# Kernel tail shared between the Vector and GpSimd engines: deeper row ring for the expert sums, rescheduled shared-FFN steps, and earlier expert counts

A Trainium2 kernel in raw Bass, reviewed for correctness before it was run.

## The reference

~~~python
import numpy as np
import jax
import jax.numpy as jnp
def _softmax(x, axis=-1):
    return jax.nn.softmax(x, axis=axis)
def _gelu(x):
    return jax.nn.gelu(x, approximate=True)
def _silu(x):
    return jax.nn.silu(x)
def _sigmoid(x):
    return jax.nn.sigmoid(x)
def _layernorm(x, axis=-1, eps=1e-05):
    m = jnp.mean(x, axis=axis, keepdims=True)
    v = jnp.var(x, axis=axis, keepdims=True)
    return (x - m) / jnp.sqrt(v + eps)
def _scatter_add(tgt, idx, src, axis=0):
    return tgt.at[idx].add(src)
def _segment_sum(src, seg, n):
    return jax.ops.segment_sum(src, seg, n)
kernel_name = 'mk_xattn_ffn_d1_seqx_r4_3f4de5'
def setup_inputs(seed: int=0):
    np.random.seed(seed)
    _w = jnp.asarray
    def _rec_inputs():
        import jax
        import jax.numpy as jnp
        _rk = jax.random.key(seed)
        x = -1.394e-06 + 0.9999 * jax.random.normal(jax.random.fold_in(_rk, 1), (4, 512, 256), jnp.float32)
        _lenS = 512 - jax.random.randint(jax.random.fold_in(_rk, 7), (4,), 0, max(1, 512 // 4) + 1, jnp.int32)
        _lenS2 = 512 - jax.random.randint(jax.random.fold_in(_rk, 8), (4,), 0, max(1, 512 // 4) + 1, jnp.int32)
        _ctx_1024P = jax.random.normal(jax.random.fold_in(_rk, 11), (4, 16, 256), jnp.float32)
        _ctx_1024c = jax.random.dirichlet(jax.random.fold_in(_rk, 511), 0.3 * jnp.ones((16,), jnp.float32), (4, 512))
        _ctx_1024t = jnp.einsum('bsk,bkd->bsd', _ctx_1024c, _ctx_1024P)
        _ctx_1024t = _ctx_1024t * jax.lax.rsqrt(jnp.mean(jnp.square(_ctx_1024t)) + 1e-12) * 0.953939
        ctx_1024 = -0.000292821 + 1.00034 * (_ctx_1024t + 0.3 * jax.random.normal(jax.random.fold_in(_rk, 611), (4, 512, 256), jnp.float32))
        return (x, ctx_1024)
    x, ctx_1024 = _rec_inputs()
    def _L0_xattn_setup():
        import jax, jax.numpy as jnp
        import numpy as np
        D_MODEL = 256
        N_HEAD = 16
        HEAD_DIM = D_MODEL // N_HEAD
        key = jax.random.key(seed)
        ks = jax.random.split(key, 9)
        B, T = (2, 512)
        s = 0.02
        return {'k': jax.random.normal(ks[0], (B, T, D_MODEL), jnp.float32), 'q': jax.random.normal(ks[1], (B, T, D_MODEL), jnp.float32), 'v': jax.random.normal(ks[2], (B, T, D_MODEL), jnp.float32), 'Wk': jax.random.normal(ks[3], (D_MODEL, D_MODEL), jnp.float32) * s, 'bk': jnp.zeros((D_MODEL,), jnp.float32), 'Wq': jax.random.normal(ks[4], (D_MODEL, D_MODEL), jnp.float32) * s, 'bq': jnp.zeros((D_MODEL,), jnp.float32), 'Wc': jax.random.normal(ks[5], (D_MODEL, D_MODEL), jnp.float32) * s, 'bc': jnp.zeros((D_MODEL,), jnp.float32)}
    _L0_xattn_all = _L0_xattn_setup()
    _L0_xattn_in = {k: v for k, v in _L0_xattn_all.items() if k in ('Wk', 'bk', 'Wq', 'bq', 'Wc', 'bc')}
    del _L0_xattn_all
    def _L0_ffn_setup():
        import jax, jax.numpy as jnp
        import numpy as np
        TOPK = 4
        key = jax.random.key(seed)
        ks = jax.random.split(key, 9)
        B, T, D = (4, 512, 256)
        E, H = (32, 128)
        HS = H * TOPK
        s = lambda k, shape, fan: jax.random.normal(k, shape, dtype=jnp.float32) / np.sqrt(fan)
        return {'x': jax.random.normal(ks[0], (B, T, D), dtype=jnp.float32), 'router_w': s(ks[1], (E, D), D), 'router_bias': jnp.zeros((E,), dtype=jnp.float32), 'gate_w': s(ks[2], (E, H, D), D), 'up_w': s(ks[3], (E, H, D), D), 'down_w': s(ks[4], (E, D, H), H), 'sgate_w': s(ks[5], (HS, D), D), 'sup_w': s(ks[6], (HS, D), D), 'sdown_w': s(ks[7], (D, HS), HS)}
    _L0_ffn_all = _L0_ffn_setup()
    _L0_ffn_in = {k: v for k, v in _L0_ffn_all.items() if k in ('router_w', 'router_bias', 'gate_w', 'up_w', 'down_w', 'sgate_w', 'sup_w', 'sdown_w')}
    del _L0_ffn_all
    return {'x': x, 'ctx_1024': ctx_1024, 'L0_xattn_Wk': _L0_xattn_in['Wk'], 'L0_xattn_bk': _L0_xattn_in['bk'], 'L0_xattn_Wq': _L0_xattn_in['Wq'], 'L0_xattn_bq': _L0_xattn_in['bq'], 'L0_xattn_Wc': _L0_xattn_in['Wc'], 'L0_xattn_bc': _L0_xattn_in['bc'], 'L0_ffn_router_w': _L0_ffn_in['router_w'], 'L0_ffn_router_bias': _L0_ffn_in['router_bias'], 'L0_ffn_gate_w': _L0_ffn_in['gate_w'], 'L0_ffn_up_w': _L0_ffn_in['up_w'], 'L0_ffn_down_w': _L0_ffn_in['down_w'], 'L0_ffn_sgate_w': _L0_ffn_in['sgate_w'], 'L0_ffn_sup_w': _L0_ffn_in['sup_w'], 'L0_ffn_sdown_w': _L0_ffn_in['sdown_w']}
def reference(x, ctx_1024, L0_xattn_Wk, L0_xattn_bk, L0_xattn_Wq, L0_xattn_bq, L0_xattn_Wc, L0_xattn_bc, L0_ffn_router_w, L0_ffn_router_bias, L0_ffn_gate_w, L0_ffn_up_w, L0_ffn_down_w, L0_ffn_sgate_w, L0_ffn_sup_w, L0_ffn_sdown_w):
    import jax
    import jax.numpy as jnp
    def _L0_xattn_ref(k, q, v, Wk, bk, Wq, bq, Wc, bc):
        import jax, jax.numpy as jnp
        import numpy as np
        D_MODEL = 256
        N_HEAD = 16
        HEAD_DIM = D_MODEL // N_HEAD
        B, T_v, C = v.shape
        T_q = q.shape[1]
        H, hd = (N_HEAD, C // N_HEAD)
        kp = k @ Wk.T + bk
        qp = q @ Wq.T + bq
        kh = kp.reshape(B, T_v, H, hd).transpose(0, 2, 1, 3)
        qh = qp.reshape(B, T_q, H, hd).transpose(0, 2, 1, 3)
        vh = v.reshape(B, T_v, H, hd).transpose(0, 2, 1, 3)
        scale = 1.0 / jnp.sqrt(jnp.asarray(hd, kh.dtype))
        att = jnp.einsum('bhqd,bhkd->bhqk', qh, kh) * scale
        att = jax.nn.softmax(att, axis=-1)
        y = jnp.einsum('bhqk,bhkd->bhqd', att, vh)
        y = y.transpose(0, 2, 1, 3).reshape(B, T_q, C)
        return y @ Wc.T + bc
    def _L0_ffn_ref(x, router_w, router_bias, gate_w, up_w, down_w, sgate_w, sup_w, sdown_w):
        import jax, jax.numpy as jnp
        import numpy as np
        TOPK = 4
        B, T, D = x.shape
        flat = x.reshape(B * T, D)
        logits = flat.astype(jnp.float32) @ router_w.T + router_bias
        scores = jax.nn.softmax(logits, axis=-1)
        topk_scores, topk_idx = jax.lax.top_k(scores, TOPK)
        topk_scores = topk_scores / jnp.clip(topk_scores.sum(axis=-1, keepdims=True), 1e-12, None)
        h = jax.nn.silu(jnp.einsum('nd,ehd->neh', flat, gate_w)) * jnp.einsum('nd,ehd->neh', flat, up_w)
        expert_out = jnp.einsum('neh,edh->ned', h, down_w)
        sel = jnp.take_along_axis(expert_out, topk_idx[:, :, None], axis=1)
        out = (sel * topk_scores.astype(flat.dtype)[:, :, None]).sum(axis=1)
        out = out + jax.nn.silu(flat @ sgate_w.T) * (flat @ sup_w.T) @ sdown_w.T
        return out.reshape(B, T, D)
    x = x + _L0_xattn_ref(ctx_1024, _layernorm(x, axis=-1), ctx_1024, L0_xattn_Wk, L0_xattn_bk, L0_xattn_Wq, L0_xattn_bq, L0_xattn_Wc, L0_xattn_bc)
    x = x + _L0_ffn_ref(_layernorm(x, axis=-1), L0_ffn_router_w, L0_ffn_router_bias, L0_ffn_gate_w, L0_ffn_up_w, L0_ffn_down_w, L0_ffn_sgate_w, L0_ffn_sup_w, L0_ffn_sdown_w)
    return x
_drawn_inputs = setup_inputs
def setup_inputs(seed=0):
    import zlib
    import numpy as np
    out = dict(_drawn_inputs(seed))
    spreads = {'L0_xattn_bk': (0.0, 0.8),
     'L0_xattn_bq': (0.0, 0.795),
     'L0_xattn_bc': (0.0, 0.1),
     'L0_ffn_router_bias': (0.0, 0.1)}
    factors = {'L0_xattn_Wk': 3.637, 'L0_xattn_Wq': 3.538}
    for name, (base, spread) in spreads.items():
        noise = np.random.default_rng([zlib.crc32(name.encode()), seed]).standard_normal(out[name].shape)
        drawn = base * np.exp(spread * noise) if base else spread * noise
        out[name] = jnp.asarray(drawn.astype(out[name].dtype))
    for name, factor in factors.items():
        out[name] = (out[name] * factor).astype(out[name].dtype)
    return out
~~~

## The kernel before

This version passed the check below.

Parts that the change does not touch are left out, as marked.

~~~python
from contextlib import ExitStack
import concourse.bass as bass
from concourse import mybir
ALU = mybir.AluOpType
ACT = mybir.ActivationFunctionType
AX = mybir.AxisListType
F32 = mybir.dt.float32
BF16 = mybir.dt.bfloat16
I32 = mybir.dt.int32
U32 = mybir.dt.uint32
P = 128
B, T, D = 4, 512, 256
N = B * T
H, HD = 16, 16
C = D // P
QT = T // P
NT = N // P
E, EH, TOPK = 32, 128, 4
SH = 512
SC = SH // P
SCALE = HD ** -0.5
LN_EPS = 1e-5
Q_PART = (0, 0, 1, 0, 2, 1)
K_PART = (0, 1, 0, 2, 0, 1)
BLOCKS = len(Q_PART)
SHIFT_ROW = BLOCKS * HD
ROWS = SHIFT_ROW + 3
GH = 4
GROUPS = B * H // GH
BG = H // GH
UNITS = QT * GH
ALL = GROUPS * UNITS
AHEAD = 27
LAG = 4
S_BANKS, M_BANKS = 3, 3
P_RING = 8
UNROLL = 4
SLOT_TILES = -(-((N * TOPK + E * (P - 1)) // P) // UNROLL) * UNROLL
SLOTS = SLOT_TILES * P
FILL_LOADS = 8
WORDS = 3 * D
M_SLOT, M_WEIGHT, M_DEST, ROW = D, D + TOPK, D + 2 * TOPK, D + 3 * TOPK
REGION = N + P
NO_TOKENS = E * REGION
DEPTH = 3
# ... lines 46 to 59 left out
        put(UNITS * g - 7, "MR", g)
        if g + 1 < GROUPS:
            put(UNITS * (g + 1) + 6, "YT", g)
    for b in range(B - 1):
        s = UNITS * BG * (b + 1)
        for u, name, c in ((11, "AT", 0), (14, "AT", 1), (19, "WC", 0), (27, "WC", 1),
                           (43, "XT", 0), (46, "XT", 1), (51, "LG", 0), (64, "RK", 0)):
            put(s + u, name, b, c)
    return at
SH_STEPS = B * SC
SH_BATCHES = 2
SH_UPS = SH_BATCHES * SC + 4
SH_AT = {1: 12, 3: 13, 6: 14, 9: 15}
SH_SUM_AT = {2: 2, 11: 3}
STAGES_AT = stage_plan()
FIRST_SLOT = min(STAGES_AT)
LAST_SLOT = ALL + LAG
ROUTE_SLOT = {b: UNITS * BG * (b + 1) + 51 for b in range(B - 1)}
ROUTE_STEPS = 8
PLACE_STEPS = 3
SCATTER_GAP = 3
LATE_STAGES = {0: ("YT", GROUPS - 1), 1: ("AT", B - 1, 0), 2: ("AT", B - 1, 1), 3: ("WC", B - 1, 0), 4: ("WC", B - 1, 1),
               6: ("XT", B - 1, 0), 7: ("XT", B - 1, 1), 8: ("LG", B - 1, 0), 10: ("RK", B - 1, 0)}
LATE_NORM, LATE_SCALING, LATE_ROUTE, LATE_COUNTS, LATE_BASES, LATE_TILES = 4, 5, 9, 11, 12, 13
STAGE_NO = {}
for _s in range(FIRST_SLOT, LAST_SLOT + 1):
    for _st in STAGES_AT.get(_s, ()):
        STAGE_NO[_st] = len(STAGE_NO)
for _half in sorted(LATE_STAGES):
    STAGE_NO[LATE_STAGES[_half]] = len(STAGE_NO)
def through(*stage):
    return STAGE_NO[stage] + 1
SCATTER_SLOTS = [ROUTE_SLOT[_b] + 18 + SCATTER_GAP * _n for _b in range(B - 2) for _n in range(QT * TOPK)]
SCATTERED_EARLY = len(SCATTER_SLOTS)
NORM_SLOTS = {(1, 0): FIRST_SLOT, (1, 1): FIRST_SLOT + 3}
for _b in range(2, B):
# ... lines 96 to 98 left out
NORM_NO = {k: n for n, k in enumerate(sorted(NORM_SLOTS, key=NORM_SLOTS.get))}
# ... lines 100 to 108 left out
def build(nc, x, ctxn, ctxT, wkT, wqT, wcT, bk, bq, bc, rwT, rb, sgT, suT, sdT, wall, out):
    slot_rows = nc.dram_tensor("slot_rows", (NO_TOKENS + P, ROW), F32, kind="Internal").ap()
    choice_rows = nc.dram_tensor("choice_rows", (N * TOPK + SLOTS, D), F32, kind="Internal").ap()
    parts_d = nc.dram_tensor("parts", (B, 2, 3, D, T), BF16, kind="Internal").ap()
    with ExitStack() as ctx:
        def sb(name, shape, dt=F32):
            return ctx.enter_context(nc.sbuf_tensor(name, shape, dt))
        def ps(name, shape, dt=F32):
            return ctx.enter_context(nc.psum_tensor(name, shape, dt))
        def sem(name):
            return ctx.enter_context(nc.semaphore(name))
# ... lines 120 to 134 left out
        late = sb("late", [P, 4 * C * T])
        def cut(arena, sizes):
            at, got = 0, []
            for n in sizes:
# ... lines 139 to 141 left out
            return got
        def chunks(ap, n):
            return ap.rearrange("p (c n) -> p c n", c=n)
        cT, cn, xnT, full0, full1, rest, part0, part1 = cut(early, [C * T] * 3 + [T] * 3 + [3 * T // 2] * 2)
        cT, cn, xnT = chunks(cT, C), chunks(cn, QT), chunks(xnT, C)
        full = [full0, full1]
        part = [chunks(p.bitcast(BF16), 3) for p in (part0, part1)]
        o_sb, y, yT, wk, wq, wc = cut(late, [T, C * T, C * T, C * D, C * D, C * D])
        y, yT, wk, wq, wc = chunks(y, QT), chunks(yT, C), chunks(wk, C), chunks(wq, C), chunks(wc, C)
        sg, su, sd, gated0, gated1, hid = cut(early, [C * SH] * 2 + [SC * D] + [T] * 2 + [SC * T])
        sg, su, sd, hid = chunks(sg, C), chunks(su, C), chunks(sd, SC), chunks(hid, SC)
        gated = [gated0, gated1]
        xg, yo, xT0, xT1, *ring = cut(late, [UNROLL * ROW, UNROLL * D, C * P, C * P, P, P, P, P])
        xg, yo, xT = chunks(xg, UNROLL), chunks(yo, UNROLL), [chunks(xT0, C), chunks(xT1, C)]
        gate, hidden = ring[0:2], ring[2:4]
        hiddenT = [sb(f"hiddenT{i}", [P, EH]) for i in range(2)]
        zring = [chunks(z, TOPK) for z in cut(weights, [TOPK * D] * 4)]
        zsum = [chunks(z, 2) for z in cut(weights, [TOPK * D] * 4 + [2 * D] * 2)[4:]]
        bk_s = sb("bk_s", [P, C])
        bq_s = sb("bq_s", [P, C])
        bc_s = sb("bc_s", [P, D])
        rw_s = sb("rw_s", [P, C, E])
        rb_s = sb("rb_s", [P, E])
        ident = sb("ident", [P, P])
        identb = sb("identb", [P, P], BF16)
        stats = sb("stats", [P, QT, 6])
        mv = sb("mv", [P, QT, 2])
        rstd = sb("rstd", [P, QT])
        minus_half = sb("minus_half", [P, QT])
        mx = sb("mx", [P, 2, UNITS])
# ... lines 172 to 283 left out
        ld_xg = [sem(f"ld_xg{i}") for i in range(UNROLL)]
        x_full = sem("x_full")
        x_rdy = sem("x_rdy")
        g_full = sem("g_full")
        g_act = sem("g_act")
        h_rdy = sem("h_rdy")
        ht_full = sem("ht_full")
        ht_rdy = sem("ht_rdy")
        y_full = sem("y_full")
        yo_rdy = sem("yo_rdy")
        dest_cp = sem("dest_cp")
        z_out = [sem(f"z_out{i}") for i in range(UNROLL)]
        ld_z = [sem(f"ld_z{i}") for i in range(4)]
        z_sum = sem("z_sum")
        block = ctx.enter_context(nc.Block())
        def slots():
            return range(FIRST_SLOT, LAST_SLOT + 1)
        def projection_no(b, name, c):
            return 4 * b + ((name == "Q") + 2 * c if b == 0 else 2 * (name == "Q") + c)
        def split_projection(eng, link, b, name, c):
            n = projection_no(b, name, c)
            eng.wait_ge(misc_free, through(name, b, c))
            eng.wait_ge(full_rdy, n + 1)
            if n:
                eng.wait_ge(split, n)
            f, p = full[n % 2], part[n % 2]
            link(eng.tensor_tensor(rest[:, :], f[:, :], p[:, 0, :], ALU.subtract))
            link(eng.tensor_copy(p[:, 1, :], rest[:, :]))
            eng.tensor_tensor(p[:, 2, :], rest[:, :], p[:, 1, :], ALU.subtract).then_inc(split, 1)
        def load_numbers(eng, ap, top, why):
            return nc.values_load_multi_w_load_instructions(ap, engines=(eng.engine,), min_val=0, max_val=top,
                                                            skip_runtime_bounds_check_because=why)[1]
        def fill_last_tiles(eng, experts):
            eng.wait_ge(fill_rdy, 1)
            for e in experts[::FILL_LOADS]:
                for first in load_numbers(eng, fill_i[0:1, e:e + FILL_LOADS], NO_TOKENS - P, "an expert has at most N tokens"):
                    eng.dma_start(slot_rows[bass.ds(first, P), :], zeros[:, :]).then_inc(filled, 16)
        @block.sync
        def _(sp):
            def load_ctx(b):
                if b:
                    sp.wait_ge(misc_full, through("K", b - 1, 1))
                sp.dma_start(cT[:, :, :], ctxT[:, b * T:(b + 1) * T].rearrange("(c p) t -> p c t", p=P)).then_inc(ld_cT, 16)
            def load_values(b):
                if b:
                    sp.wait_ge(v_rdy, b)
                sp.dma_start(cn[:, :, :], ctxn[b * T:(b + 1) * T, :].rearrange("(k p) d -> p k d", p=P)).then_inc(ld_cn, 16)
            def load_x(b):
                sp.dma_start(xres[:, b * QT:(b + 1) * QT, :],
                             x[b * T:(b + 1) * T, :].rearrange("(k p) d -> p k d", p=P)).then_inc(ld_x[b], 16)
# ... lines 334 to 341 left out
            for i in range(2):
                sp.dma_start(ks[i][SHIFT_ROW:ROWS, :, :], ones[:, :].unsqueeze(1).to_broadcast([3, H, T])).then_inc(ones_in, 16)
            load_x(1)
            load_x(2)
# ... lines 346 to 350 left out
            def store_parts(b, name, c):
                n = projection_no(b, name, c)
                sp.wait_ge(split, n + 1)
                sp.dma_start(parts_d[b, int(name == "Q"), :, c * P:(c + 1) * P, :].rearrange("s p t -> p s t"),
                             part[n % 2][:, :, :]).then_inc(parts_out[n % 2], 16)
            def stack(b, name, c=None):
                n = projection_no(b, name, 1 if c is None else c)
                if c is None:
# ... lines 359 to 364 left out
                for i, s in enumerate(which):
                    sp.dma_start(dst[i * HD:(i + 1) * HD, heads, :],
                                 parts_d[b, int(name == "Q"), s, cols].rearrange("(h d) t -> d h t", d=HD))\
                        .then_inc(opnd[b % 2] if c is None else opnd_first[c], 16)
            def shift_rows(g):
                b, gg = divmod(g, BG)
                sp.wait_ge(misc_free, through("MR", g))
                sp.dma_start(qs[b % 2][SHIFT_ROW:ROWS, gg * GH:(gg + 1) * GH, :], mrow[:, :]).then_inc(shift[g % 2], 16)
            for s in slots():
# ... lines 374 to 401 left out
                if s == ALL:
                    sp.wait_ge(pv_done, ALL)
                    q = E * WORDS // 4
                    for i in range(4):
                        sp.dma_start(weights[:, i * q:(i + 1) * q], wall[:, i * q:(i + 1) * q]).then_inc(ld_w, 16)
                b, u = divmod(s, UNITS * BG)
                if 1 <= b + 1 < B and (b or u):
# ... lines 409 to 414 left out
            sp.wait_ge(filled, 16 * (E + 1))
            sp.wait_ge(scattered, 16 * NT * TOPK)
            def tile_rows_from(k):
                return load_numbers(sp, tile_row_i[0:1, bass.ds(k, UNROLL)], NO_TOKENS, "a tile starts within its expert's rows")
            def load_rows(k, r, first):
                if not isinstance(k, int):
                    sp.wait_ge(x_full, k - UNROLL + 1)
                    sp.wait_ge(meta_2, k - UNROLL + 1)
                sp.dma_start(xg[:, r, :], slot_rows[bass.ds(first, P), :]).then_inc(ld_xg[r], 16)
            for k, first in enumerate(tile_rows_from(0)):
                load_rows(k, k, first)
            with sp.Fori(1, SLOT_TILES // UNROLL) as i:
                for r, first in enumerate(tile_rows_from(i * UNROLL)):
                    load_rows(i * UNROLL + r, r, first)
            for i in range(UNROLL):
                sp.wait_ge(z_out[i], 16 * (SLOT_TILES // UNROLL))
            for t in range(NT):
                if t >= 4:
                    sp.wait_ge(z_sum, t - 3)
                sp.dma_start(zring[t % 4], choice_rows[SLOTS + t * P * TOPK:SLOTS + (t + 1) * P * TOPK, :].rearrange("(p j) d -> p j d", j=TOPK))\
                    .then_inc(ld_z[t % 4], 16)
        @block.tensor
        def _(pe):
            def stage(name, *arg):
                no = STAGE_NO[(name, *arg)]
                if no:
                    pe.wait_ge(misc_free, no)
                if name in ("K", "Q"):
                    b, c = arg
                    if name == "K":
                        pe.wait_ge(ld_cT, 16 * (b + 1))
                        pe.wait_ge(ld_wk, 16)
                    else:
                        pe.wait_ge(misc_free, through("NT", b, 1))
                        pe.wait_ge(ld_wq, 16)
                    w, act = (wk, cT) if name == "K" else (wq, xnT)
# ... lines 451 to 494 left out
                elif name == "RK":
                    b = arg[0]
                    pe.wait_ge(mask_rdy, b + 1)
                    pe.wait_ge(consts, 1)
                    m = mask[:, b, :, :].rearrange("p t e -> p (t e)")
# ... lines 500 to 503 left out
            for s in slots():
                if 0 <= s < ALL:
# ... lines 506 to 512 left out
                    pe.matmul(s_bank[s % S_BANKS][:, :], ks[b % 2][0:ROWS, h, t * P:(t + 1) * P], qs[b % 2][0:ROWS, h, :],
                              start=True, stop=True).then_inc(s_full, 1)
                n = s + AHEAD
                if 0 <= n < ALL:
# ... lines 517 to 523 left out
                    pe.matmul(m_bank[n % M_BANKS][:, :], qs[b % 2][0:SHIFT_ROW, h, t * P:(t + 1) * P],
                              ks[b % 2][0:SHIFT_ROW, h, :], start=True, stop=True).then_inc(m_full, 1)
                late = (s - LAG) % UNITS if s >= LAG + UNITS else None
                for n in {0: (), 1: (s - LAG - 1, s - LAG)}.get(late, (s - LAG,)):
                    if 0 <= n < ALL:
                        g, b, h, t, j = unit(n)
                        if n % (UNITS * BG) == 0:
                            pe.wait_ge(v_rdy, b + 1)
                        if n % UNITS == 0 and g:
                            pe.wait_ge(o_rdy, g)
                        pe.wait_ge(exp_done, n + 1)
                        pe.matmul(o_bank[0][32 * j:32 * (j + 1), :], vaug[b % 2][:, t, h, :], expo[n % P_RING],
                                  start=t == 0, stop=t == QT - 1).then_inc(pv_done, 1)
                for st in STAGES_AT.get(s, ()):
                    stage(*st)
            small = s_bank[2]
            def beside(half):
                if half in LATE_STAGES:
                    stage(*LATE_STAGES[half])
                if half == LATE_COUNTS:
                    pe.matmul(small[0:E, 0:1], mask[:, B, 0, :], onesb[:, 0:1], start=True, stop=True).then_inc(counts, 1)
                if half == LATE_BASES:
                    pe.wait_ge(tiles_rdy, 1)
                    pe.matmul(small[:, 64:64 + 2 * E], tiles_b[:, :], upto[:, :, :].rearrange("p a b -> p (a b)"),
                              start=True, stop=True)
                    pe.matmul(small[0:1, 128:128 + E], fill_f[:, :], ident[0:E, 0:E], start=True, stop=True).then_inc(bases, 1)
                if half == LATE_TILES:
                    pe.wait_ge(tile_rdy, 1)
                    n = slice(0, SLOT_TILES)
                    pe.matmul(small[0:1, 256:256 + SLOT_TILES], tile_eb[n, 0:1], identb[n, n], start=True, stop=True)
                    pe.matmul(small[:, 384:384 + SLOT_TILES], tile_rb[n, :], ident[n, n], start=True, stop=True)\
                        .then_inc(tile_rows, 1)
            def shared_up(k):
# ... lines 557 to 563 left out
                mm.then_inc(sg_full, 1)
            def shared_down(k):
                b, c = divmod(k, SC)
                pe.wait_ge(sg_hid, k + 1)
                if c == 0 and b:
                    pe.wait_ge(sd_out, 2 * b)
                for t in range(QT):
                    mm = pe.matmul(o_bank[t // 2][:, t % 2 * D:(t % 2 + 1) * D], hid[:, c, t * P:(t + 1) * P], sd[:, c, :],
# ... lines 572 to 586 left out
            for k in range(SH_BATCHES * SC + 1, SH_UPS):
                shared_up(k)
            pe.wait_ge(sd_out, 2 * SH_BATCHES)
            pe.wait_ge(sg_hid, SH_UPS)
            pe.wait_ge(offs_rdy, 1)
# ... lines 592 to 596 left out
            def step(k, r, w1, w3):
                fixed = isinstance(k, int)
                if not fixed or k < SLOT_TILES:
                    pe.wait_ge(ld_xg[r], 16 * (k // UNROLL + 1) if fixed else (k - r) * (16 // UNROLL) + 16)
                    for i in range(C):
                        mm = pe.transpose(s_bank[r % 2][:, i * P:(i + 1) * P], xg[:, r, i * P:(i + 1) * P], ident[:, :])
# ... lines 603 to 614 left out
                if not fixed or 3 <= k <= SLOT_TILES + 2:
# ... lines 616 to 619 left out
                    pe.matmul(y_bank[q][:, 0:D], hiddenT[q][:, :], weights[:, bass.ds(w3 + C * D, D)],
                              start=True, stop=True).then_inc(y_full, 1)
            w = load_offsets(0, UNROLL - 1)
            for k in range(UNROLL):
                step(k, k, w[k - 1] if k else None, w[k - 3] if k >= 3 else None)
            with pe.Fori(1, SLOT_TILES // UNROLL) as i:
                w = load_offsets(i * UNROLL - 3, UNROLL + 2)
                for r in range(UNROLL):
                    step(i * UNROLL + r, r, w[r + 2], w[r])
            w = load_offsets(SLOT_TILES - 3, 3)
            for k in range(DEPTH):
                step(SLOT_TILES + k, k, w[2], w[k])
            for done in (x_rdy, h_rdy, ht_rdy, yo_rdy):
                pe.wait_ge(done, SLOT_TILES)
            down = SH_BATCHES * SC
            for k in range(SH_UPS, SH_STEPS):
                shared_up(k)
                for d in range(down, k):
                    shared_down(d)
                down = k
            shared_down(SH_STEPS - 1)
        @block.scalar
        def _(act):
            def stage(name, *arg):
                if name in ("K", "Q"):
                    b, c = arg
                    n = projection_no(b, name, c)
                    act.wait_ge(misc_full, through(name, *arg))
                    if n == 0:
                        act.wait_ge(ld_b, 32)
                    if n >= 2:
                        act.wait_ge(split, n - 1)
                        act.wait_ge(parts_out[n % 2], 16 * (n // 2))
# ... lines 653 to 670 left out
            for s in slots():
# ... lines 672 to 685 left out
                for b, slot in ROUTE_SLOT.items():
                    if s == slot + 2:
                        router_exp(b)
            def beside(half):
                if half in LATE_STAGES:
                    stage(*LATE_STAGES[half])
                if half == LATE_ROUTE:
                    router_exp(B - 1)
            def shared_gate(k):
                act.wait_ge(sg_full, k + 1)
                if k >= 2:
# ... lines 697 to 702 left out
            def step(k, r):
# ... lines 704 to 712 left out
                if not fixed or 3 <= k <= SLOT_TILES + 2:
# ... lines 714 to 716 left out
                    if not fixed:
                        act.wait_ge(z_out[o], (k - r) * (16 // UNROLL) - (16 if r < DEPTH else 0))
                    elif k - 3 >= UNROLL:
                        act.wait_ge(z_out[o], 16 * ((k - 3) // UNROLL))
                    act.activation(yo[:, o, :], [s_bank[2], misc][q][:, 0:D], ACT.Copy,
                                   scale=chosen[:, bass.ds(k - 3, 1), 0]).then_inc(yo_rdy, 1)
            for k in range(2 * UNROLL):
                step(k, k % UNROLL)
            with act.Fori(2, SLOT_TILES // UNROLL) as i:
                for r in range(UNROLL):
                    step(i * UNROLL + r, r)
            for k in range(SLOT_TILES, SLOT_TILES + DEPTH):
                step(k, k % UNROLL)
            gates = sorted(SH_AT.items())
            for t in range(NT):
                b = t // QT
                while gates and gates[0][0] <= (t if b < SH_BATCHES else (b + 1) * QT - 1):
                    shared_gate(gates.pop(0)[1])
                act.wait_ge(z_sum, t + 1)
                if b >= SH_BATCHES:
                    act.wait_ge(sd_out, 2 * (b + 1))
                act.dma_start(out[t * P:(t + 1) * P, :], xres[:, t, :]).then_inc(stored, 16)
            act.wait_ge(stored, 16 * NT)
        @block.gpsimd
        def _(pool):
            chain = [0]
            small = s_bank[2]
            def link(ins):
                chain[0] += 1
                ins.then_inc(pchain, 1)
                pool.wait_ge(pchain, chain[0])
            link(pool.memset(ident[:, :], 0.0))
            link(pool.affine_select(out=ident[:, :], in_=ident[:, :], compare_op=ALU.not_equal, fill=1.0, base=0,
# ... lines 750 to 752 left out
            link(pool.memset(zeros[:, :], 0.0))
            pool.nop().then_inc(zero_rdy, 1)
            for i in range(2):
                link(pool.memset(vaug[i], 0.0))
# ... lines 757 to 788 left out
            def norm_scaling(which, b):
# ... lines 790 to 801 left out
                if which == 2:
                    pool.wait_ge(misc_full, through("NT", b, 1))
                for t in range(QT):
                    last = pool.tensor_scalar(xrow[:, b * QT + t, 0:D], xres[:, b * QT + t, :], mv[:, t, 0:1],
                                              rstd[:, t:t + 1], ALU.subtract, ALU.mult)
                last.then_inc(norm1 if which == 1 else norm2, 1)
                pool.wait_ge(norm1 if which == 1 else norm2, b + 1)
                pool.nop().then_inc(scaled, 1)
                if which == 1:
                    add_bias(b)
            def scatter_tokens(n):
                t, j = divmod(n, TOPK)
                pool.wait_ge(slots_rdy, t // QT + 1)
                pool.indirect_dma_start(slot_rows, bass.IndirectOffsetOnAxis(ap=slot_i[:, n:n + 1], axis=0),
                                        xrow[:, t, :], None).then_inc(scattered, 16)
            for s in slots():
                if s == 2:
# ... lines 819 to 837 left out
            def fetch_destinations(k, r):
                if not isinstance(k, int) or k >= UNROLL:
                    pool.wait_ge(z_out[r], k // UNROLL * 16 if isinstance(k, int) else (k - r) * (16 // UNROLL))
                pool.wait_ge(meta_4, k + 1)
                pool.tensor_copy(dest_k[r][:, :], dest[:, bass.ds(k, 1)]).then_inc(dest_cp, 1)
            def scatter(k, r):
                pool.wait_ge(yo_rdy, k + 1)
                pool.wait_ge(dest_cp, k + 1)
                if not isinstance(k, int) or k + 1 < SLOT_TILES:
                    fetch_destinations(k + 1, (r + 1) % UNROLL)
                pool.indirect_dma_start(choice_rows, bass.IndirectOffsetOnAxis(ap=dest_k[r][:, 0:1], axis=0),
                                        yo[:, r, :], None).then_inc(z_out[r], 16)
            fetch_destinations(0, 0)
            for k in range(UNROLL):
                scatter(k, k)
            with pool.Fori(1, SLOT_TILES // UNROLL - 1) as i:
                for r in range(UNROLL):
                    scatter(i * UNROLL + r, r)
            for k in range(SLOT_TILES - UNROLL, SLOT_TILES):
                scatter(k, k % UNROLL)
        @block.vector
        def _(dve):
            chain = [0]
            small = s_bank[2]
            def link(ins):
                chain[0] += 1
                ins.then_inc(dchain, 1)
                dve.wait_ge(dchain, chain[0])
            dve.memset(ones[:, :], 1.0).then_inc(ones_rdy, 1)
            def split_maxima(g, step):
                m = mx[:, g % 2, :].rearrange("p (t j) -> p t j", t=QT)
                r = mres[:, :].rearrange("p (t j) -> p t j", t=QT)
                if step == 0:
# ... lines 871 to 881 left out
            def norm_scaling(which, b):
                done = norm1 if which == 1 else norm2
                dve.wait_ge(rstd_rdy, which)
                for t in range(QT):
                    last = dve.tensor_scalar(xrow[:, b * QT + t, 0:D], xres[:, b * QT + t, :], mv[:, t, 0:1],
                                             rstd[:, t:t + 1], ALU.subtract, ALU.mult)
                last.then_inc(done, 1)
                dve.wait_ge(done, b + 1)
            def norm_statistics(which, b, t):
                no = NORM_NO[(which, b)]
# ... lines 892 to 906 left out
            def stage(name, *arg):
# ... lines 908 to 922 left out
                elif name == "WC":
# ... lines 924 to 926 left out
                    r = xres[:, b * QT + 2 * half:b * QT + 2 * half + 2, :]
                    dve.tensor_tensor(r, misc[:, :].rearrange("p (t n) -> p t n", t=2), r, ALU.add).then_inc(misc_free, 1)
                elif name == "LG":
                    b = arg[0]
                    dve.wait_ge(misc_full, through(name, *arg))
                    dve.tensor_tensor(logits[:, :, :], misc[:, 0:QT * E].rearrange("p (t e) -> p t e", t=QT),
                                      rb_s[:, :].unsqueeze(1).to_broadcast([P, QT, E]), ALU.add).then_inc(misc_free, 1)
                elif name == "RK":
                    b = arg[0]
                    dve.wait_ge(misc_full, through(name, *arg))
                    dve.tensor_tensor(pos[:, :, :], misc[:, 0:QT * E].rearrange("p (t e) -> p t e", t=QT),
                                      region_e[:, :].unsqueeze(1).to_broadcast([P, QT, E]), ALU.add).then_inc(misc_free, 1)
            def route_sub(b):
                dve.wait_ge(misc_free, through("LG", b, 0))
# ... lines 941 to 943 left out
            def route(b, step):
# ... lines 945 to 975 left out
                elif step == 7:
                    with nc.allow_low_precision(reason="zeros and ones are exact"):
                        link(dve.tensor_reduce(mask[:, b, 1:, :], onehot[:, :, :, :].rearrange("p t j e -> p t e j"), AX.X, ALU.add))
                        dve.tensor_reduce(mask[:, b + 1, 0, :], mask[:, b, :, :].rearrange("p t e -> p e t"), AX.X, ALU.add)\
                            .then_inc(mask_rdy, 1)
            def place(b, step):
                n = slice(b * QT * TOPK, (b + 1) * QT * TOPK)
# ... lines 983 to 988 left out
                elif step == 2:
                    dve.tensor_scalar(xrow[:, b * QT:(b + 1) * QT, M_SLOT:M_SLOT + TOPK],
                                      slot_f[:, n].rearrange("p (t j) -> p t j", j=TOPK), 1.0, None, ALU.add)
                    link(dve.tensor_copy(slot_i[:, n], slot_f[:, n]))
                    dve.nop().then_inc(slots_rdy, 1)
            for s in slots():
                for st in STAGES_AT.get(s - 1, ()):
# ... lines 996 to 998 left out
                if 0 <= n < ALL:
# ... lines 1000 to 1003 left out
                    dve.tensor_reduce(mx[:, g % 2, t * GH + j:t * GH + j + 1], m_bank[n % M_BANKS][:, :], AX.X, ALU.max,
                                      negate=True).then_inc(m_done, 1)
                g, u = divmod(n - UNITS, UNITS)
                if 0 <= g < GROUPS and u < 2:
# ... lines 1008 to 1016 left out
                        if s == slot + t // 2 * norm_gap(which, b):
                            norm_statistics(which, b, t)
                for b, slot in ROUTE_SLOT.items():
                    if s == slot + 1:
                        route_sub(b)
                    for step in range(ROUTE_STEPS):
                        if s == slot + 4 + step:
                            route(b, step)
                    for step in range(PLACE_STEPS):
                        if s == slot + 15 + step:
                            place(b, step)
            def beside(half):
                if half in LATE_STAGES:
                    stage(*LATE_STAGES[half])
                if half == LATE_NORM:
                    for t in range(QT):
                        norm_statistics(2, B - 1, t)
                if half == LATE_SCALING:
                    norm_scaling(2, B - 1)
                if LATE_STAGES.get(half) == ("LG", B - 1, 0):
                    route_sub(B - 1)
                if half == LATE_ROUTE:
                    for step in range(ROUTE_STEPS):
                        route(B - 1, step)
                if LATE_STAGES.get(half) == ("RK", B - 1, 0):
                    for step in range(PLACE_STEPS):
                        place(B - 1, step)
                if half == LATE_COUNTS:
                    dve.wait_ge(counts, 1)
                    link(dve.tensor_scalar(cnt_i[:, :], small[0:E, 0:1], float(P - 1), None, ALU.add))
                    link(dve.tensor_scalar(cnt_i[:, :], cnt_i[:, :], P.bit_length() - 1, None, ALU.logical_shift_right))
                    dve.tensor_tensor(fill_f[:, :], small[0:E, 0:1], region_p[:, :], ALU.add)
                    link(dve.tensor_copy(tiles_b[:, :], cnt_i[:, 0:1].to_broadcast([E, P])))
                    dve.nop().then_inc(tiles_rdy, 1)
                if half == LATE_BASES:
                    dve.wait_ge(bases, 1)
                    dve.tensor_copy(fill_i[:, :], small[0:1, 128:128 + E]).then_inc(fill_rdy, 1)
                    ends = small[:, 64 + E:64 + 2 * E]
                    link(dve.tensor_scalar(tile_cmp[:, :], ends, iota_p[:, 0:1], None, ALU.is_le))
                    dve.tensor_reduce(tile_e[:, :], tile_cmp[:, :], AX.X, ALU.add)
                    link(dve.tensor_tensor(tile_cmp[:, :], ends, tile_cmp[:, :], ALU.mult))
                    link(dve.tensor_reduce(tile_0[:, :], tile_cmp[:, :], AX.X, ALU.max))
                    dve.tensor_scalar(tile_ok[:, :], tile_e[:, :], float(E), None, ALU.is_lt)
                    link(dve.tensor_scalar(tile_e[:, :], tile_e[:, :], float(E - 1), None, ALU.min))
                    link(dve.tensor_tensor(tile_0[:, :], iota_p[:, :], tile_0[:, :], ALU.subtract))
                    dve.tensor_scalar(tile_r[:, :], tile_e[:, :], float(REGION), float(-NO_TOKENS), ALU.mult, ALU.add)
# ... lines 1063 to 1068 left out
                if half == LATE_TILES:
# ... lines 1070 to 1073 left out
                    link(dve.tensor_scalar(offs[:, :], small[0:1, 256:256 + SLOT_TILES], float(WORDS), None, ALU.mult))
                    dve.nop().then_inc(offs_rdy, 1)
            def shared_sum(b):
                dve.wait_ge(sd_full, SC * (b + 1))
                for i in range(2):
                    r = xres[:, b * QT + 2 * i:b * QT + 2 * i + 2, :]
                    dve.tensor_tensor(r, o_bank[i][:, :].rearrange("p (t n) -> p t n", t=2), r, ALU.add).then_inc(sd_out, 1)
            def shared_hidden(k):
                dve.wait_ge(sg_act, k + 1)
# ... lines 1083 to 1091 left out
            def step(k, r):
                fixed = isinstance(k, int)
                if not fixed or k < SLOT_TILES:
                    dve.wait_ge(ld_xg[r], 16 * (k // UNROLL + 1) if fixed else (k - r) * (16 // UNROLL) + 16)
                    dve.tensor_scalar(mine[:, r % 2, :], xg[:, r, M_SLOT:M_SLOT + TOPK], my_row[:, bass.ds(k, 1)], None,
                                      ALU.is_equal).then_inc(meta_1, 1)
# ... lines 1098 to 1100 left out
                    dve.tensor_tensor(both[:, r % 2, :, :], xg[:, r, M_WEIGHT:ROW].rearrange("p (a j) -> p a j", a=2),
                                      mine[:, r % 2, :].unsqueeze(1).to_broadcast([P, 2, TOPK]), ALU.mult).then_inc(meta_2, 1)
                if not fixed or 1 <= k <= SLOT_TILES:
                    dve.wait_ge(meta_3, k)
# ... lines 1105 to 1109 left out
                if not fixed or k < SLOT_TILES:
                    dve.wait_ge(meta_2, k + 1)
                    dve.tensor_reduce(chosen[:, bass.ds(k, 1), :].rearrange("p o a -> p (o a)"), both[:, r % 2, :, :], AX.X,
                                      ALU.add).then_inc(meta_3, 1)
            for k in range(UNROLL):
                step(k, k)
            with dve.Fori(1, SLOT_TILES // UNROLL) as i:
                for r in range(UNROLL):
                    step(i * UNROLL + r, r)
            step(SLOT_TILES, 0)
            for t in range(NT):
                if t in SH_AT:
                    shared_hidden(SH_AT[t])
                z, a = zring[t % 4], zsum[t % 2]
                dve.wait_ge(ld_z[t % 4], 16 * (t // 4 + 1))
                link(dve.tensor_tensor(a, z[:, 0:2, :], z[:, 2:4, :], ALU.add))
                link(dve.tensor_tensor(a[:, 0, :], a[:, 0, :], a[:, 1, :], ALU.add))
                dve.tensor_tensor(xres[:, t, :], xres[:, t, :], a[:, 0, :], ALU.add).then_inc(z_sum, 1)
                if t in SH_SUM_AT:
                    dve.wait_ge(z_sum, t + 1)
                    shared_sum(SH_SUM_AT[t])
def kernel(x, ctx_1024, L0_xattn_Wk, L0_xattn_bk, L0_xattn_Wq, L0_xattn_bq, L0_xattn_Wc, L0_xattn_bc, L0_ffn_router_w,
           L0_ffn_router_bias, L0_ffn_gate_w, L0_ffn_up_w, L0_ffn_down_w, L0_ffn_sgate_w, L0_ffn_sup_w, L0_ffn_sdown_w):
    import numpy as np
    import concourse.bacc as bacc
    from concourse.bass_utils import run_bass_kernel_spmd
    def flat(a):
        return np.ascontiguousarray(np.asarray(a).reshape(N, D))
    def turned(a):
        return np.ascontiguousarray(np.asarray(a).T)
    def columns(a):
        return np.ascontiguousarray(np.asarray(a).reshape(C, P).T)
    def spread(a):
        return np.ascontiguousarray(np.broadcast_to(np.asarray(a), (P, a.shape[0])))
# ... lines 1144 to 1154 left out
    aps = {n: nc.dram_tensor(f"in_{n}", a.shape, F32, kind="ExternalInput").ap() for n, a in arrays.items()}
    out = nc.dram_tensor("out_rows", (N, D), F32, kind="ExternalOutput").ap()
# ... lines 1157 to 1160 left out
~~~

## The change

The last phase adds each token's four expert rows to the residual and finishes the shared FFN for batches 2 and 3. The change gives five of the sixteen tiles to GpSimd, deepens the load ring from four slots to eight, issues the shared gate steps earlier and the down steps in groups of at most two, and moves the shared sums. ScalarE then stores a tile once the engine that owns it has summed it. Separately, the expert-count matmul and its Vector work move ahead of the last rank stage, so the tile bases are ready one half-step sooner.

~~~diff
--- before.py
+++ after.py
@@ -68,10 +68,14 @@
     return at
 SH_STEPS = B * SC
 SH_BATCHES = 2
 SH_UPS = SH_BATCHES * SC + 4
-SH_AT = {1: 12, 3: 13, 6: 14, 9: 15}
-SH_SUM_AT = {2: 2, 11: 3}
+SH_AT = {0: 12, 2: 13, 5: 14, 8: 15}
+POOL_TILES = (2, 5, 8, 11, 13)
+VECTOR_TILES = [_t for _t in range(NT) if _t not in POOL_TILES]
+GATES_AHEAD = 2
+Z_RING = 8
+SH_SUM_AT = {4: 2, 10: 3}
 STAGES_AT = stage_plan()
 FIRST_SLOT = min(STAGES_AT)
 LAST_SLOT = ALL + LAG
 ROUTE_SLOT = {b: UNITS * BG * (b + 1) + 51 for b in range(B - 1)}
@@ -79,9 +83,9 @@
 PLACE_STEPS = 3
 SCATTER_GAP = 3
 LATE_STAGES = {0: ("YT", GROUPS - 1), 1: ("AT", B - 1, 0), 2: ("AT", B - 1, 1), 3: ("WC", B - 1, 0), 4: ("WC", B - 1, 1),
                6: ("XT", B - 1, 0), 7: ("XT", B - 1, 1), 8: ("LG", B - 1, 0), 10: ("RK", B - 1, 0)}
-LATE_NORM, LATE_SCALING, LATE_ROUTE, LATE_COUNTS, LATE_BASES, LATE_TILES = 4, 5, 9, 11, 12, 13
+LATE_NORM, LATE_SCALING, LATE_ROUTE, LATE_COUNTS, LATE_BASES, LATE_TILES = 4, 5, 9, 10, 11, 13
 STAGE_NO = {}
 for _s in range(FIRST_SLOT, LAST_SLOT + 1):
     for _st in STAGES_AT.get(_s, ()):
         STAGE_NO[_st] = len(STAGE_NO)
@@ -154,10 +158,10 @@
         xg, yo, xT0, xT1, *ring = cut(late, [UNROLL * ROW, UNROLL * D, C * P, C * P, P, P, P, P])
         xg, yo, xT = chunks(xg, UNROLL), chunks(yo, UNROLL), [chunks(xT0, C), chunks(xT1, C)]
         gate, hidden = ring[0:2], ring[2:4]
         hiddenT = [sb(f"hiddenT{i}", [P, EH]) for i in range(2)]
-        zring = [chunks(z, TOPK) for z in cut(weights, [TOPK * D] * 4)]
-        zsum = [chunks(z, 2) for z in cut(weights, [TOPK * D] * 4 + [2 * D] * 2)[4:]]
+        zring = [chunks(z, TOPK) for z in cut(weights, [TOPK * D] * Z_RING)]
+        zsum = [chunks(z, 2) for z in cut(weights, [TOPK * D] * Z_RING + [2 * D] * 4)[Z_RING:]]
         bk_s = sb("bk_s", [P, C])
         bq_s = sb("bq_s", [P, C])
         bc_s = sb("bc_s", [P, D])
         rw_s = sb("rw_s", [P, C, E])
@@ -292,10 +296,11 @@
         y_full = sem("y_full")
         yo_rdy = sem("yo_rdy")
         dest_cp = sem("dest_cp")
         z_out = [sem(f"z_out{i}") for i in range(UNROLL)]
-        ld_z = [sem(f"ld_z{i}") for i in range(4)]
+        ld_z = [sem(f"ld_z{i}") for i in range(Z_RING)]
         z_sum = sem("z_sum")
+        pool_sum = sem("pool_sum")
         block = ctx.enter_context(nc.Block())
         def slots():
             return range(FIRST_SLOT, LAST_SLOT + 1)
         def projection_no(b, name, c):
@@ -317,8 +322,19 @@
             eng.wait_ge(fill_rdy, 1)
             for e in experts[::FILL_LOADS]:
                 for first in load_numbers(eng, fill_i[0:1, e:e + FILL_LOADS], NO_TOKENS - P, "an expert has at most N tokens"):
                     eng.dma_start(slot_rows[bass.ds(first, P), :], zeros[:, :]).then_inc(filled, 16)
+        def wait_summed(eng, t):
+            if t in POOL_TILES:
+                eng.wait_ge(pool_sum, POOL_TILES.index(t) + 1)
+            else:
+                eng.wait_ge(z_sum, VECTOR_TILES.index(t) + 1)
+        def sum_tile(eng, link, t, n, sums, done):
+            z, a = zring[t % Z_RING], sums[n % 2]
+            eng.wait_ge(ld_z[t % Z_RING], 16 * (t // Z_RING + 1))
+            link(eng.tensor_tensor(a, z[:, 0:2, :], z[:, 2:4, :], ALU.add))
+            link(eng.tensor_tensor(a[:, 0, :], a[:, 0, :], a[:, 1, :], ALU.add))
+            eng.tensor_tensor(xres[:, t, :], xres[:, t, :], a[:, 0, :], ALU.add).then_inc(done, 1)
         @block.sync
         def _(sp):
             def load_ctx(b):
                 if b:
@@ -428,12 +444,12 @@
                     load_rows(i * UNROLL + r, r, first)
             for i in range(UNROLL):
                 sp.wait_ge(z_out[i], 16 * (SLOT_TILES // UNROLL))
             for t in range(NT):
-                if t >= 4:
-                    sp.wait_ge(z_sum, t - 3)
-                sp.dma_start(zring[t % 4], choice_rows[SLOTS + t * P * TOPK:SLOTS + (t + 1) * P * TOPK, :].rearrange("(p j) d -> p j d", j=TOPK))\
-                    .then_inc(ld_z[t % 4], 16)
+                if t >= Z_RING:
+                    wait_summed(sp, t - Z_RING)
+                sp.dma_start(zring[t % Z_RING], choice_rows[SLOTS + t * P * TOPK:SLOTS + (t + 1) * P * TOPK, :].rearrange("(p j) d -> p j d", j=TOPK))\
+                    .then_inc(ld_z[t % Z_RING], 16)
         @block.tensor
         def _(pe):
             def stage(name, *arg):
                 no = STAGE_NO[(name, *arg)]
@@ -537,12 +553,13 @@
                 for st in STAGES_AT.get(s, ()):
                     stage(*st)
             small = s_bank[2]
             def beside(half):
+                if half == LATE_COUNTS:
+                    pe.wait_ge(mask_rdy, B)
+                    pe.matmul(small[0:E, 0:1], mask[:, B, 0, :], onesb[:, 0:1], start=True, stop=True).then_inc(counts, 1)
                 if half in LATE_STAGES:
                     stage(*LATE_STAGES[half])
-                if half == LATE_COUNTS:
-                    pe.matmul(small[0:E, 0:1], mask[:, B, 0, :], onesb[:, 0:1], start=True, stop=True).then_inc(counts, 1)
                 if half == LATE_BASES:
                     pe.wait_ge(tiles_rdy, 1)
                     pe.matmul(small[:, 64:64 + 2 * E], tiles_b[:, :], upto[:, :, :].rearrange("p a b -> p (a b)"),
                               start=True, stop=True)
@@ -633,12 +650,14 @@
                 pe.wait_ge(done, SLOT_TILES)
             down = SH_BATCHES * SC
             for k in range(SH_UPS, SH_STEPS):
                 shared_up(k)
-                for d in range(down, k):
-                    shared_down(d)
-                down = k
-            shared_down(SH_STEPS - 1)
+                for _ in range(2):
+                    if down < k:
+                        shared_down(down)
+                        down += 1
+            for k in range(down, SH_STEPS):
+                shared_down(k)
         @block.scalar
         def _(act):
             def stage(name, *arg):
                 if name in ("K", "Q"):
@@ -726,16 +745,13 @@
                 for r in range(UNROLL):
                     step(i * UNROLL + r, r)
             for k in range(SLOT_TILES, SLOT_TILES + DEPTH):
                 step(k, k % UNROLL)
-            gates = sorted(SH_AT.items())
+            gates = sorted(SH_AT)
             for t in range(NT):
-                b = t // QT
-                while gates and gates[0][0] <= (t if b < SH_BATCHES else (b + 1) * QT - 1):
-                    shared_gate(gates.pop(0)[1])
-                act.wait_ge(z_sum, t + 1)
-                if b >= SH_BATCHES:
-                    act.wait_ge(sd_out, 2 * (b + 1))
+                while gates and gates[0] - GATES_AHEAD <= t:
+                    shared_gate(SH_AT[gates.pop(0)])
+                wait_summed(act, t)
                 act.dma_start(out[t * P:(t + 1) * P, :], xres[:, t, :]).then_inc(stored, 16)
             act.wait_ge(stored, 16 * NT)
         @block.gpsimd
         def _(pool):
@@ -854,8 +870,11 @@
                 for r in range(UNROLL):
                     scatter(i * UNROLL + r, r)
             for k in range(SLOT_TILES - UNROLL, SLOT_TILES):
                 scatter(k, k % UNROLL)
+            for n, t in enumerate(POOL_TILES):
+                pool.wait_ge(sd_out, 2 * (t // QT + 1))
+                sum_tile(pool, link, t, n, zsum[2:4], pool_sum)
         @block.vector
         def _(dve):
             chain = [0]
             small = s_bank[2]
@@ -1025,8 +1044,15 @@
                     for step in range(PLACE_STEPS):
                         if s == slot + 15 + step:
                             place(b, step)
             def beside(half):
+                if half == LATE_COUNTS:
+                    dve.wait_ge(counts, 1)
+                    link(dve.tensor_scalar(cnt_i[:, :], small[0:E, 0:1], float(P - 1), None, ALU.add))
+                    link(dve.tensor_scalar(cnt_i[:, :], cnt_i[:, :], P.bit_length() - 1, None, ALU.logical_shift_right))
+                    dve.tensor_tensor(fill_f[:, :], small[0:E, 0:1], region_p[:, :], ALU.add)
+                    link(dve.tensor_copy(tiles_b[:, :], cnt_i[:, 0:1].to_broadcast([E, P])))
+                    dve.nop().then_inc(tiles_rdy, 1)
                 if half in LATE_STAGES:
                     stage(*LATE_STAGES[half])
                 if half == LATE_NORM:
                     for t in range(QT):
@@ -1040,15 +1066,8 @@
                         route(B - 1, step)
                 if LATE_STAGES.get(half) == ("RK", B - 1, 0):
                     for step in range(PLACE_STEPS):
                         place(B - 1, step)
-                if half == LATE_COUNTS:
-                    dve.wait_ge(counts, 1)
-                    link(dve.tensor_scalar(cnt_i[:, :], small[0:E, 0:1], float(P - 1), None, ALU.add))
-                    link(dve.tensor_scalar(cnt_i[:, :], cnt_i[:, :], P.bit_length() - 1, None, ALU.logical_shift_right))
-                    dve.tensor_tensor(fill_f[:, :], small[0:E, 0:1], region_p[:, :], ALU.add)
-                    link(dve.tensor_copy(tiles_b[:, :], cnt_i[:, 0:1].to_broadcast([E, P])))
-                    dve.nop().then_inc(tiles_rdy, 1)
                 if half == LATE_BASES:
                     dve.wait_ge(bases, 1)
                     dve.tensor_copy(fill_i[:, :], small[0:1, 128:128 + E]).then_inc(fill_rdy, 1)
                     ends = small[:, 64 + E:64 + 2 * E]
@@ -1119,16 +1138,12 @@
             step(SLOT_TILES, 0)
             for t in range(NT):
                 if t in SH_AT:
                     shared_hidden(SH_AT[t])
-                z, a = zring[t % 4], zsum[t % 2]
-                dve.wait_ge(ld_z[t % 4], 16 * (t // 4 + 1))
-                link(dve.tensor_tensor(a, z[:, 0:2, :], z[:, 2:4, :], ALU.add))
-                link(dve.tensor_tensor(a[:, 0, :], a[:, 0, :], a[:, 1, :], ALU.add))
-                dve.tensor_tensor(xres[:, t, :], xres[:, t, :], a[:, 0, :], ALU.add).then_inc(z_sum, 1)
                 if t in SH_SUM_AT:
-                    dve.wait_ge(z_sum, t + 1)
                     shared_sum(SH_SUM_AT[t])
+                if t in VECTOR_TILES:
+                    sum_tile(dve, link, t, VECTOR_TILES.index(t), zsum[0:2], z_sum)
 def kernel(x, ctx_1024, L0_xattn_Wk, L0_xattn_bk, L0_xattn_Wq, L0_xattn_bq, L0_xattn_Wc, L0_xattn_bc, L0_ffn_router_w,
            L0_ffn_router_bias, L0_ffn_gate_w, L0_ffn_up_w, L0_ffn_down_w, L0_ffn_sgate_w, L0_ffn_sup_w, L0_ffn_sdown_w):
     import numpy as np
     import concourse.bacc as bacc
~~~

## The check

The check is the build for the chip, then a run in the instruction-level simulator with its race detector on. The run must end, and the outputs must be finite and agree with the reference within bounds. The ways it can end:

A. it passes
B. a data race: two accesses to the same memory (SBUF, PSUM or DRAM) that nothing orders, a PSUM bank conflict among them
C. a semaphore race: a wait that different increments can meet, or an increment or clear that is not ordered with a wait and can change what the wait sees
D. deadlock or hang: instructions wait on each other for ever, whether the build finds the cycle, the simulator stops, or the run times out
E. NaN or inf turns up in an output or on the way
F. wrong values: finite, but they differ from the reference by more than the check allows
G. a read of memory that was never written or still holds another tile's data, or an access out of bounds
H. the build refuses the kernel: no space, an operand or instruction that the hardware rules do not allow, or a check of the builder such as low-precision accumulation
I. the chip stops the program with an error

## The review, before the run

**Ring storage.** `zring` takes 8 × 1024 words of `weights` and `zsum` takes 4 × 512, which is 10240 of the `E * WORDS` = 24576 words. The expert weights there are dead before the first write. SP waits for every `z_out`; each scatter followed `yo_rdy`, and that followed the PE reads. Vector and GpSimd touch `zsum` only after `ld_z`, so they inherit that order.

**Ring reuse.** SP reloads slot `t % 8` after `wait_summed(sp, t - Z_RING)`, which names the engine that owned tile t-8. For t = 10 and 13 that is `pool_sum` 1 and 2; for t = 8, 9, 11, 12, 14, 15 it is `z_sum` 1 to 6. `ld_z` values are 16 for tiles 0–7 and 32 for tiles 8–15. Only one load per semaphore is in flight.

**Counts.** `VECTOR_TILES` is 0, 1, 3, 4, 6, 7, 9, 10, 12, 14, 15, so `z_sum` ends at 11 and `pool_sum` at 5. Each has one incrementing engine, in order, and all waits use the matching index.

**`xres`.** Vector's `shared_sum` writes it, then the tile's owner adds to it, then ScalarE stores it.
- GpSimd waits `sd_out` at 2, 4, 6, 6, 8 for tiles 2, 5, 8, 11, 13. These are the totals after batches 0, 1, 2, 2, 3.
- Vector runs `shared_sum(2)` at t = 4 before tile 9, and `shared_sum(3)` at t = 10 before tile 12. Linked operations lie between each pair.
- ScalarE's dropped `sd_out` wait is covered: each `z_sum` or `pool_sum` increment comes after the shared sum.
- The dropped `z_sum` wait before `shared_sum` protected no shared bytes: the tiles that it writes are not yet summed there.

**`zsum` reuse, the place of least trust.** The third operation of `sum_tile` does not increment the chain, and its buffer is rewritten two sums later. The linked operations of the sum between were issued after it, so their completion covers it if the engine completes in order. The old Vector loop relied on exactly this. GpSimd's `norm_scaling` likewise puts the only increment of its scaling loop on `last`. Each GpSimd core also stays on its own partitions here. Vector uses `zsum[0:2]` and GpSimd `zsum[2:4]`.

**Deadlock in the tail.**
- PE order is up 12, down 8, 9, up 13, down 10, 11, up 14, down 12, 13, up 15, down 14, down 15.
- Down 12 needs `sd_out` 6, that is `shared_sum(2)` at Vector t = 4, which needs `sd_full` 12. Down 11 is already issued.
- Hidden 13 (t = 2) needs gate 13, which ScalarE issues at t = 0 and which needs up 13.
- Gate 14 comes before store 3, and its up 14 needs at most hidden 12 (t = 0).
- Gate 15 comes after store 5. It needs up 15, behind down 12 and 13, so Vector t = 4 frees it. No cycle exists.
- `hid` reuse: up 13, 14 and 15 follow down 9, 10 and 11, so the new order does not weaken it. Up 12 keeps its place.
- The body of `shared_up` is not shown. Ups 9–11 already ran back to back with no downs, so it must guard its own banks.

**Counts move.** PE now has its own `pe.wait_ge(mask_rdy, B)`. `route(B - 1, 7)` brings `mask_rdy` to 4 on the instruction that writes `mask[:, B, 0, :]`. `onesb` was already covered by `consts` in earlier rank stages. Vector's half 10 waits `counts`, which PE issues just before the rank matmul that Vector already waited for. `small` is `s_bank[2]` and the rank stage uses `misc`, so no bank is shared. The bases matmul rewrites `small` only after `tiles_rdy`, behind Vector's reads. `STAGE_NO` is unchanged.

**Operands and numerics.** GpSimd touches only SBUF fp32 with 128 partitions. The addition order within a tile is unchanged. Five semaphores are added, against the 256 on the core in the Trainium skill's overview page, of which some are reserved.

Chances: A 0.87, B 0.05, C 0.01, D 0.03, E 0.00, F 0.02, G 0.01, H 0.01, I 0.00.
Forecast: A.

## The result

The version passed the check.

## Which parts matter

Each of these was run through the same check:

- the change without its part at lines 541 to 640 (from `if half in LATE_STAGES:`) of the kernel before: passed the check
- the change without its part at lines 1029 to 1131 (from `if half in LATE_STAGES:`) of the kernel before: failed with a data race ("RaceCondition: Single-core race (core 0) / WRITE(weights) without proper synchronization with prior op READ(weights) which is DVE instruction #1191, but this WRITE is only synchronized with DVE instructions through #1189. The current op is SDMA packets on HWDGE queue of SP (qSPDynamicHW) engines 0,1,2,3,4,5,6,7,8,9,10,11,12,13,14,15 (#260 on engine 0). / Prior Instruction I-6441 : DVE TensorTensor wait:S[ld_z2]>=16 out=[dt.float32@weights_set+8192:[[24576, 128], [1, 512]]] in=[dt.float32@weights_set+2048:[[24576, 128], [1, 512]], dt.float32@weights_set+2")

## Why

The whole change passed. Two runs with a part left out help to say what holds it up.

**Ring slots with two owners.** Tiles are now summed by two engines, so "the slot is free" is reported on two semaphores. SP picks the right one:

`wait_summed(sp, t - Z_RING)`

- Slots of tiles 2 and 5 wait for `pool_sum` 1 and 2.
- Slots of tiles 0, 1, 3, 4, 6, 7 wait for `z_sum` 1 to 6.
- The increment sits on the last add of `sum_tile`. The first add, the one that reads `z`, is linked and has been waited for by then.

The run without the Vector part shows what this agreement is worth. Vector then keeps the old loop, which is written to sum all sixteen tiles.

- The reported read waits `S[ld_z2]>=16`, reads `weights_set+2048` and writes `weights_set+8192`.
- 2048 is 2 × 1024, so the source is `zring[2]`. 8192 is 8 × 1024, so the destination is `zsum[0]`. That is the first add of tile 2.
- The only later load into that slot is tile 10's. It waits for `pool_sum` 1, because tile 2 belongs to GpSimd, and nothing there follows Vector's read.
- SP's earlier waits for tiles 8 and 9 reach `z_sum` 2, Vector's tile 1. This fits "only synchronized with DVE instructions through #1189", though the body of `shared_hidden` is left out, so the instructions in between cannot be counted.

By the code, that mix would also read wrong slots: old tile 4 waits for `ld_z[0]` at 32 and reads `zring[0]`, which then holds tile 8.

**`xres` across engines.** Vector adds the shared FFN and GpSimd adds the expert rows. What orders them is:

`pool.wait_ge(sd_out, 2 * (t // QT + 1))`

It gives 2, 4, 6, 6, 8 for tiles 2, 5, 8, 11, 13. Without the `+ 1`, tile 8 would wait for 4, and GpSimd's add would be unordered with `shared_sum(2)` (not run). Vector's own tiles of batches 2 and 3 follow the sum in its queue with linked operations between, `shared_sum(2)` at t = 4 before tile 9 and `shared_sum(3)` at t = 10 before tile 12. ScalarE stores only after the owner's final add, so its dropped `sd_out` wait is covered.

**Tail order.** Down 15 waits for `sg_hid` 16, which hidden 15 gives at Vector's t = 8. `shared_sum(3)` waits for `sd_full` 16 at t = 10, after that. Placed at t = 7 it would come before hidden 15 in Vector's own queue, and Vector would wait on down 15 for ever (not run).

**Counts before rank.** In the new PE order the count matmul no longer stands behind the rank stage's mask wait. This line replaces it:

`pe.wait_ge(mask_rdy, B)`

Without it nothing shown would order the matmul after Vector's `route(B - 1, 7)` (not run). Vector now waits for `counts` before draining the rank result. PE's count matmul needs no Vector step of half 10, so no cycle arises.

The run without the PE part passed. There PE issues rank first and counts second, while Vector takes them in the other order. It also keeps the old order of downs. The two PE edits, taken as a pair, are therefore not needed for the check to pass.

**What is not settled.** Each run removed two edits of one engine together, and the Vector run stopped at its first conflict, so it gives no outputs to compare for the moved counts on Vector alone. The single waits were not removed one by one. Nothing shown gives a time, so whether the new split is faster is open.

## On a chip

The pass shows no speed gain: the Trainium skill's page on SBUF says a Vector instruction with two SBUF inputs and a GpSimd instruction that reads SBUF exclude each other for the whole instruction. Both engines run such adds in `sum_tile`, so their overlap may be smaller than planned. No chip run is shown.

## The review in hindsight

The forecast was right. The step that the runs bear on most directly was matching each ring reload to the engine that owned the earlier tile: "SP reloads slot `t % 8` after `wait_summed(sp, t - Z_RING)`, which names the engine that owned tile t-8", with the values counted out. The run without the Vector part failed in exactly that relation, when the tile's reader and the semaphore's owner no longer agreed.

The place it trusted least was the reuse of `zsum`, which the detector accepted on both engines. That ranking cost nothing, since the argument given there (two linked operations of the sum in between) is the one the code supports, on its stated condition that the engine completes in order. Of the two, the ring hand-off is the one with a failing run behind it.

The deadlock walk holds when checked again: gates 12 and 13 at ScalarE's t = 0, gate 14 at t = 3, gate 15 at t = 6, each before any wait that depends on it. The guards inside `shared_up` were rightly named as not visible.

## What to carry to other kernels

When a loop's work is split between two engines, every party that waits for "item t is done" must wait on an increment that follows that item's owner finishing it, here the owner's own semaphore. Check the ring reload, the store and the owner lists together, item by item, since a loader and a reader that disagree about one owner gave a data race here. Count the ring depth, the load semaphore's modulus and its target value in the same pass on all engines that use the ring.
